# The Pool engine's gather loop: a one-word scratch tensor and a small Pool write with each indirect DMA

A Trainium2 kernel in raw Bass, reviewed for correctness before it was run.

## The reference

~~~python
import numpy as np
import jax
import jax.numpy as jnp
def _softmax(x, axis=-1):
    return jax.nn.softmax(x, axis=axis)
def _gelu(x):
    return jax.nn.gelu(x, approximate=True)
def _silu(x):
    return jax.nn.silu(x)
def _sigmoid(x):
    return jax.nn.sigmoid(x)
def _layernorm(x, axis=-1, eps=1e-05):
    m = jnp.mean(x, axis=axis, keepdims=True)
    v = jnp.var(x, axis=axis, keepdims=True)
    return (x - m) / jnp.sqrt(v + eps)
def _scatter_add(tgt, idx, src, axis=0):
    return tgt.at[idx].add(src)
def _segment_sum(src, seg, n):
    return jax.ops.segment_sum(src, seg, n)
kernel_name = 'mk_gnn_resnorm_d1_gnn_r8_42d599'
def setup_inputs(seed: int=0):
    np.random.seed(seed)
    _w = jnp.asarray
    def _rec_inputs():
        import jax
        import jax.numpy as jnp
        _gk = jax.random.key(seed)
        x = -0.000202 + 1 * jax.random.normal(jax.random.fold_in(_gk, 1), (6250, 128), jnp.float32)
        src = jax.random.randint(jax.random.fold_in(_gk, 2), (100000,), 0, 6250, jnp.int32)
        dst = jnp.minimum((6250 * jax.random.uniform(jax.random.fold_in(_gk, 3), (100000,)) ** 2.0).astype(jnp.int32), 49999)
        _o = jnp.argsort(dst, stable=True)
        src = src[_o]
        dst = dst[_o]
        return (x, src, dst)
    x, src, dst = _rec_inputs()
    def _L0_gnn_setup():
        import jax, jax.numpy as jnp
        import numpy as np
        N_NODES = 6250
        N_EDGES = 100000
        NODE_DIM = 128
        HIDDEN = 256
        def _glorot(key, shape):
            fan_in, fan_out = (shape[0], shape[1])
            lim = np.sqrt(6.0 / (fan_in + fan_out)).astype(np.float32)
            return jax.random.uniform(key, shape, jnp.float32, -lim, lim)
        key = jax.random.key(seed)
        ks = jax.random.split(key, 12)
        node_features = jax.random.normal(ks[0], (N_NODES, NODE_DIM), jnp.float32)
        edge_index = jax.random.randint(ks[1], (2, N_EDGES), 0, N_NODES, jnp.int64)
        return {'node_features': node_features, 'edge_index': edge_index, 'Wm1': _glorot(ks[2], (2 * NODE_DIM, HIDDEN)), 'bm1': jnp.zeros((HIDDEN,), jnp.float32), 'Wm2': _glorot(ks[3], (HIDDEN, HIDDEN)), 'bm2': jnp.zeros((HIDDEN,), jnp.float32), 'Wm3': _glorot(ks[4], (HIDDEN, NODE_DIM)), 'bm3': jnp.zeros((NODE_DIM,), jnp.float32), 'Wn1': _glorot(ks[5], (2 * NODE_DIM, HIDDEN)), 'bn1': jnp.zeros((HIDDEN,), jnp.float32), 'Wn2': _glorot(ks[6], (HIDDEN, NODE_DIM)), 'bn2': jnp.zeros((NODE_DIM,), jnp.float32)}
    _L0_gnn_all = _L0_gnn_setup()
    _L0_gnn_in = {k: v for k, v in _L0_gnn_all.items() if k in ('Wm1', 'bm1', 'Wm2', 'bm2', 'Wm3', 'bm3', 'Wn1', 'bn1', 'Wn2', 'bn2')}
    del _L0_gnn_all
    return {'x': x, 'src': src, 'dst': dst, 'L0_gnn_Wm1': _L0_gnn_in['Wm1'], 'L0_gnn_bm1': _L0_gnn_in['bm1'], 'L0_gnn_Wm2': _L0_gnn_in['Wm2'], 'L0_gnn_bm2': _L0_gnn_in['bm2'], 'L0_gnn_Wm3': _L0_gnn_in['Wm3'], 'L0_gnn_bm3': _L0_gnn_in['bm3'], 'L0_gnn_Wn1': _L0_gnn_in['Wn1'], 'L0_gnn_bn1': _L0_gnn_in['bn1'], 'L0_gnn_Wn2': _L0_gnn_in['Wn2'], 'L0_gnn_bn2': _L0_gnn_in['bn2']}
def reference(x, src, dst, L0_gnn_Wm1, L0_gnn_bm1, L0_gnn_Wm2, L0_gnn_bm2, L0_gnn_Wm3, L0_gnn_bm3, L0_gnn_Wn1, L0_gnn_bn1, L0_gnn_Wn2, L0_gnn_bn2):
    import jax
    import jax.numpy as jnp
    def _L0_gnn_ref(node_features, edge_index, Wm1, bm1, Wm2, bm2, Wm3, bm3, Wn1, bn1, Wn2, bn2):
        import jax, jax.numpy as jnp
        import numpy as np
        N_NODES = 6250
        N_EDGES = 100000
        NODE_DIM = 128
        HIDDEN = 256
        def _glorot(key, shape):
            fan_in, fan_out = (shape[0], shape[1])
            lim = np.sqrt(6.0 / (fan_in + fan_out)).astype(np.float32)
            return jax.random.uniform(key, shape, jnp.float32, -lim, lim)
        num_nodes = node_features.shape[0]
        row, col = (edge_index[0], edge_index[1])
        msg_in = jnp.concatenate([node_features[row], node_features[col]], axis=-1)
        h = jax.nn.relu(msg_in @ Wm1 + bm1)
        h = jax.nn.relu(h @ Wm2 + bm2)
        messages = h @ Wm3 + bm3
        agg = jax.ops.segment_sum(messages, col, num_segments=num_nodes)
        count = jax.ops.segment_sum(jnp.ones((messages.shape[0],), messages.dtype), col, num_segments=num_nodes)
        agg = agg / jnp.clip(count, 1.0)[:, None]
        node_in = jnp.concatenate([node_features, agg], axis=-1)
        upd = jax.nn.relu(node_in @ Wn1 + bn1) @ Wn2 + bn2
        return node_features + upd
    edge_index = jnp.stack([src, dst])
    x = _layernorm(x + _L0_gnn_ref(x, edge_index, L0_gnn_Wm1, L0_gnn_bm1, L0_gnn_Wm2, L0_gnn_bm2, L0_gnn_Wm3, L0_gnn_bm3, L0_gnn_Wn1, L0_gnn_bn1, L0_gnn_Wn2, L0_gnn_bn2), axis=-1)
    return x
_drawn_inputs = setup_inputs
def setup_inputs(seed=0):
    import zlib
    import numpy as np
    out = dict(_drawn_inputs(seed))
    spreads = {'L0_gnn_bm1': (0.0, 0.79),
     'L0_gnn_bm2': (0.0, 0.382),
     'L0_gnn_bm3': (0.0, 0.382),
     'L0_gnn_bn1': (0.0, 0.1),
     'L0_gnn_bn2': (0.0, 0.1)}
    factors = {}
    for name, (base, spread) in spreads.items():
        noise = np.random.default_rng([zlib.crc32(name.encode()), seed]).standard_normal(out[name].shape)
        drawn = base * np.exp(spread * noise) if base else spread * noise
        out[name] = jnp.asarray(drawn.astype(out[name].dtype))
    for name, factor in factors.items():
        out[name] = (out[name] * factor).astype(out[name].dtype)
    return out
~~~

## The kernel before

This version passed the check below.

Parts that the change does not touch are left out, as marked.

~~~python
from contextlib import ExitStack
import numpy as np
import concourse.bass as bass
from concourse import mybir
F32 = mybir.dt.float32
F32R = mybir.dt.float32r
I32 = mybir.dt.int32
I16 = mybir.dt.int16
ALU = mybir.AluOpType
ACT = mybir.ActivationFunctionType
AX = mybir.AxisListType
P = 128
TB = 2
EB = TB * P
U = 4
R = 4
RB = 4
RC = 2
AHEAD = 2
BACK = 5
LAG = AHEAD + 1
XB = 7
XA = 5
SPAN = 64
STRIDE = 96
QUARTER = 32
EPS = 1e-5
WHY = "worked out from nodes' numbers"
def gnn_layer(nc, x, src, dst, Wm1, bm1, Wm2, bm2, Wm3, bm3, Wn1, bn1, Wn2, bn2, out):
    N, D = x.shape
    (E,) = src.shape
    H = Wm1.shape[1]
    KH = H // P
    NW = -(-N // P)
    NLAST = N - (NW - 1) * P
    NBE = -(-E // EB)
    NB = -(-NBE // U) * U
    GR = 4
    BG = NB // GR
    NI = NB // U
    PAD_DST = NW * P - 1
    GW = 4
    NG = -(-NW // GW)
    HC = H + 2
    NFE = (NW * P - 1) // SPAN
    assert D == P and H == 2 * P and BG <= P and NI >= 5 and BACK == U + 1 and NW >= 4 and NW * P > N
    assert NW % GW == 1
    assert NG >= 11 and NW <= 64 and NFE < 128 and U == R and U % RB == 0 and U == 2 * RC
    a_table = nc.dram_tensor("a_table", [NW * P, H], F32, kind="Internal").ap()
    b_table = nc.dram_tensor("b_table", [(NW * P + SPAN) * 2, H], F32, kind="Internal").ap()
    rel_dram = nc.dram_tensor("rel_dram", [NB, EB], I16, kind="Internal").ap()
    mm_dram = nc.dram_tensor("mm_dram", [NB, 2], I32, kind="Internal").ap()
    with ExitStack() as ctx:
        def sb(name, shape, dt):
            return ctx.enter_context(nc.sbuf_tensor(name, shape, dt))
        def sem(name):
            return ctx.enter_context(nc.semaphore(name))
        f_x = sb("f_x", [P, NW, D], F32)
        agg = sb("agg", [P, (NW + 1) * HC], F32)
        iota16 = sb("iota16", [P, TB, P], I16)
        node_half_i = sb("node_half_i", [P, NFE + 1], I32)
        node_half = sb("node_half", [P, NFE + 1], F32)
        first_node = sb("first_node", [P, NW], F32)
        from_quarter = sb("from_quarter", [P, P // QUARTER], F32)
        to_quarter = sb("to_quarter", [P, P // QUARTER], F32)
        src_idx = sb("src_idx", [P, NB * TB], I32)
        dst_col = sb("dst_col", [P, NB * TB], F32)
        words_sp = sb("words_sp", [1, NB], I32)
        words_act = sb("words_act", [1, NB + 2 * U], I32)
        words_pe = sb("words_pe", [1, NB + 2 * U], I32)
        words_dve = sb("words_dve", [1, NB + 2 * U], I32)
        flags_act = sb("flags_act", [1, NI], I32)
        w2 = sb("w2", [P, 2, KH, H], F32R)
        b2_bc = sb("b2_bc", [P, TB, H], F32)
        b3_rows = sb("b3_rows", [P, H], F32R)
        bn2_rows = sb("bn2_rows", [P, D], F32R)
        wc = sb("wc", [P, 2, KH, H], F32R)
        wn2 = sb("wn2", [P, KH, D], F32)
        bn1_col = sb("bn1_col", [P, KH], F32)
        ones2 = sb("ones2", [P, P], F32R)
        ident = sb("ident", [P, P], F32)
        a_edge = sb("a_edge", [P, R * TB, H], F32)
        rel = sb("rel", [P, RC, 2 * EB], I16)
        b_win = sb("b_win", [P, RB, H], F32R)
        b_far = sb("b_far", [P, H], F32R)
        onehot_t = sb("onehot_t", [P, 3, EB], F32R)
        onehot = sb("onehot", [P, U + 1, TB, P], F32R)
        h1 = sb("h1", [P, U, 2, KH * EB], F32R)
        h2_hi = sb("h2_hi", [P, U, TB, HC], F32R)
        h2_lo = sb("h2_lo", [P, U, TB, H], F32R)
        FAR = 2
        FURTHER = U
        WORK = 11910
        work = sb("work", [P, WORK], F32)
        bank = [ctx.enter_context(nc.psum_tensor(f"bank{i}", [P, 512], F32)) for i in range(4)]
        sums = ctx.enter_context(nc.psum_tensor("sums", [P, 1024], F32))
        bank += [sums[:, 0:512], sums[:, 512:1024]]
        bank += [ctx.enter_context(nc.psum_tensor(f"bank{i}", [P, 512], F32)) for i in range(6, 8)]
        SUM = 4
        H2 = (2, 3, 6, 7)
        wab = h1[:, 0, :, :]
        b1_bc = rel[:, :, :].rearrange("p c e -> p (c e)").bitcast(F32)[:, 0:H]
        x_parts = [[h2_lo[:, 2 * k + a, :, :] for a in range(2)] for k in range(2)]
        x_parts += [[h2_hi[:, 2 * k + a, :, 0:H] for a in range(2)] for k in range(2)]
        x_parts += [[h1[:, 3, a, :].rearrange("p (q c) -> p q c", q=2) for a in range(2)]]
        x_parts += [[onehot[:, 2 * a:2 * a + 2, :, :].rearrange("p s t n -> p s (t n)") for a in range(2)]]
        x_parts += [[b_win[:, 2 * a:2 * a + 2, :] for a in range(2)]]
        assert XB == len(x_parts)
        wna = onehot_t[:, 0:2, :]
        class Carve:
            def __init__(self, region, limit):
                self.region, self.at, self.limit = region, 0, limit
            def __call__(self, *shape):
                cols = int(np.prod(shape))
                v = self.region[:, self.at:self.at + cols]
                self.at += cols
                assert self.at <= self.limit, self.at
                if len(shape) == 2:
                    return v.rearrange("p (a b) -> p a b", a=shape[0])
                if len(shape) == 3:
                    return v.rearrange("p (a b c) -> p a b c", a=shape[0], b=shape[1])
                if len(shape) == 4:
                    return v.rearrange("p (a b c d) -> p a b c d", a=shape[0], b=shape[1], c=shape[2])
                return v
        carve = Carve(a_edge[:, :, :].rearrange("p a h -> p (a h)"), R * TB * H)
        edges_in = carve(2 * GR * EB).bitcast(I32)
        carve = Carve(work, WORK)
        hx_more = carve(NW * P)
        a_out = carve(2, GW, H)
        b_out = [v.rearrange("p (w a h) -> p w a h", w=GW, a=2) for v in (
            carve(GW * 2 * H).bitcast(F32R),
            h1[:, 1:3, :, :].rearrange("p s a e -> p (s a e)"),
            a_edge[:, :, :].rearrange("p a h -> p (a h)").bitcast(F32R))]
        wn1 = carve(2, H)
        w3 = carve(KH, D)
        w3_t = carve(KH * P)
        b3_col = carve(2)
        b3_hi, b3_lo = carve(H), carve(H)
        carve = Carve(agg, NW * HC)
        row_quarter = carve(NB).bitcast(I32)
        row_third = carve(NB).bitcast(I32)
        row_start = carve(NB).bitcast(I32)
        row_in = carve(2 * NB).bitcast(I32)
        row_far = carve(NB + 2).bitcast(I32)
        row_more = carve(NB).bitcast(I32)
        row_step, row_end = carve(NB).bitcast(I32), carve(NB).bitcast(I32)
        row_cross, row_half = carve(NB).bitcast(I32), carve(NB).bitcast(I32)
        edges_f = carve(2 * GR, EB)
        rel_win = carve(GR, EB)
        rel16 = carve(GR * EB // 2).bitcast(I16)
        rows_in = carve(D)
        rows_hi = carve(D)
        rows_lo = carve(D)
        minmax = carve(2 * GR)
        minmax_i = carve(2 * GR).bitcast(I32)
        first_quarter = carve(GR).bitcast(I32)
        first_third = carve(GR).bitcast(I32)
        first_start = carve(GR)
        dst_place = carve(GR, EB).bitcast(I32)
        dst_range = carve(GR, EB).bitcast(I32)
        w_stage = carve(4 * H)
        zeros = carve(2 * H)
        carve = Carve(work, WORK)
        hx = [f_x[:, :, :].rearrange("p w d -> p (w d)"), carve(NW * P)]
        x_res = carve(3, GW, D)
        f_cnt, f_rec = carve(2, GW), carve(2, GW)
        f_mean = carve(2, GW, HC)
        f_feat = h2_lo[:, :, :, :].rearrange("p s t h -> p (s t h)").rearrange("p (k c n) -> p k c n", k=2, c=KH)
        f_feat_lo = h1[:, 2:4, :, :]
        f_bn, f_mv = carve(2, GW, 6), carve(2, GW, 2)
        f_ve, f_sd, f_rs, f_nb = carve(2, GW), carve(2, GW), carve(2, GW), carve(2, GW)
        f_row = [h1[:, k, 0, :] for k in range(2)]
        F_ROW, F_UPD = 5, 4
        F_HID = ((2, 3), (6, 7))
        s_w = sem("s_wm1_loaded")
        s_b1 = sem("s_bm1_loaded")
        s_rows = sem("s_bn2_loaded")
        s_b2 = sem("s_b2_loaded")
        s_w2in = sem("s_w2_loaded")
        s_wn = sem("s_wn1_loaded")
        s_bn1 = sem("s_bn1_loaded")
        s_w3 = sem("s_w3_loaded")
        s_w3t = sem("s_w3_transposed")
        s_w3c = sem("s_w3_t_copied")
        s_wcp = sem("s_w3_wn1_product")
        s_wcc = sem("s_w3_wn1_copied")
        s_b3 = sem("s_b3_parts")
        s_w2s = sem("s_w2_split")
        s_edges = sem("s_edges_loaded")
        s_pad = sem("s_padding_set")
        s_zeros = sem("s_ident_zeroed")
        s_half = sem("s_half_nodes")
        s_const = sem("s_constants")
        s_wz = sem("s_words_zeroed")
        s_hi = sem("s_weights_hi")
        s_lo = sem("s_bias_parts")
        s_split = sem("s_weights_split")
        s_wnas = sem("s_wn1_split")
        s_efd = sem("s_dst_as_float")
        s_efs = sem("s_src_as_float")
        s_mm = sem("s_min_max")
        s_wi = sem("s_min_max_int")
        s_rel = sem("s_edges_relative_to_windows")
        s_rel16 = sem("s_edges_relative_to_nodes")
        s_scr = sem("s_min_max_stored")
        s_scr_rel = sem("s_relative_stored")
        s_row = sem("s_rows_loaded")
        s_rw = sem("s_words_made")
        s_fl = sem("s_flags_made")
        s_et = sem("s_edges_transposed")
        s_ec = sem("s_edge_columns")
        s_x = [sem(f"s_x_loaded{g}") for g in range(NG)]
        s_xz = sem("s_last_x_zeroed")
        s_xt = sem("s_x_transposed")
        s_xh = sem("s_x_hi")
        s_xl = sem("s_x_lo")
        s_pa = sem("s_a_product")
        s_pb = sem("s_b_product")
        s_ac = sem("s_a_copied")
        s_as = [sem(f"s_a_stored{k}") for k in range(2)]
        s_bh = sem("s_b_hi")
        s_bl = sem("s_b_lo")
        s_bs = [sem(f"s_b_stored{k}") for k in range(3)]
        s_hx = sem("s_hx_product")
        s_hxa = sem("s_hx_copied")
        s_bz = sem("s_b_end_stored")
        s_zero = sem("s_agg_zeroed")
        s_g = [sem(f"s_gathered{k}") for k in range(R)]
        s_rc = [sem(f"s_rel_loaded{c}") for c in range(RC)]
        s_bw = [sem(f"s_b_win_loaded{c}") for c in range(RB)]
        s_bf = sem("s_b_far_loaded")
        s_ot = [sem(f"s_onehot_t_made{k}") for k in range(U)]
        s_otf = sem("s_far_onehot_t_made")
        s_ex = sem("s_expanded")
        s_exf = sem("s_far_expanded")
        s_h1h = sem("s_h1_hi")
        s_h1l = [sem(f"s_h1_lo{k}") for k in range(U)]
        s_w2 = sem("s_last_h2_product")
# ... lines 239 to 286 left out
        TWICE = (XA, XA + 3)
# ... lines 288 to 290 left out
        X_LAST = [NG - 1, NG - 2, NG - 3]
        assert x_groups(NG) == sorted(X_LAST) and all(g >= XB + x for x in range(NG - 3) for g in (XB + x,)
                                                      if x not in x_groups(g))
        X_ORDER = [k for k in range(NG - 3)] + X_LAST
# ... lines 295 to 298 left out
        BOTH = (NG - 4) // 3 * 3
# ... lines 300 to 342 left out
        ACT_TOP = PAD_DST + 2**13 * NFE
        PE_TOP = NFE + 128 * (NW - 1) + 2**13
        DVE_TOP = 255 + 256 + 512 * NFE + 2**16 * (NW - 1) + 2**22
# ... lines 346 to 352 left out
                if rows:
                    loads.append((n, g, 0, rows, EB))
            if E % EB:
                loads.append((n, GR - 1, rows, 1, E % EB))
        NPAIR = pair(NG - 1, (size(NG - 1) + 1) // 2 - 1)
        block = ctx.enter_context(nc.Block())
        @block.sync
        def _(sp):
            def load_x(g):
                if g < NG - 1:
                    sp.dma_start(f_x[:, g * GW:(g + 1) * GW, :].rearrange("p n d -> p (n d)"), node_rows(x, g)
                                 ).then_inc(s_x[g], 16)
                else:
                    sp.wait_ge(s_xz, 1)
                    sp.dma_start(f_x[0:NLAST, NW - 1, :], x[N - NLAST:N, :]).then_inc(s_x[g], 16)
            load_x(0)
            sp.dma_start(w_stage[:, 0:2 * H].rearrange("p (k h) -> p k h", k=2),
                         Wm1.rearrange("(k p) h -> p k h", p=P)).then_inc(s_w, 16)
            load_x(1)
            sp.dma_start(b1_bc, bm1.partition_broadcast(P)).then_inc(s_b1, 16)
            load_x(2)
            sp.wait_ge(s_pad, 2)
            for n, g, row, rows, edges in loads:
                at, e0 = (n * GR + g) * EB, (g * BG + row) * EB
                sp.dma_start(edges_in[row:row + rows, at:at + edges],
                             (dst, src)[n][e0:e0 + rows * edges].rearrange("(b e) -> b e", e=edges)
                             ).then_inc(s_edges, 16)
            load_x(3)
            sp.dma_start(wn1[:, :, :], Wn1.rearrange("(k p) d -> p k d", p=P)).then_inc(s_wn, 16)
            load_x(4)
            sp.dma_start(w_stage[:, 2 * H:4 * H].rearrange("p (k h) -> p k h", k=2),
                         Wm2.rearrange("(k p) h -> p k h", p=P)).then_inc(s_w2in, 16)
            sp.dma_start(rows_in[0:2, :], bn2.partition_broadcast(2)).then_inc(s_rows, 16)
            for k in range(KH):
                sp.dma_start(bn1_col[:, k:k + 1], bn1[k * P:(k + 1) * P].rearrange("(p o) -> p o", o=1)
                             ).then_inc(s_bn1, 16)
            for g in range(5, NG):
                load_x(g)
            for t in range(TB):
                sp.dma_start(b2_bc[:, t, :], bm2.partition_broadcast(P)).then_inc(s_b2, 16)
            sp.dma_start(w3[:, :, :], Wm3.rearrange("(k p) d -> p k d", p=P)).then_inc(s_w3, 16)
            for k in range(2):
                sp.dma_start(b3_col[:, k:k + 1], bm3.rearrange("(p o) -> p o", o=1)).then_inc(s_w3, 16)
            sp.dma_start(wn2[:, :, :], Wn2.rearrange("(k p) d -> p k d", p=P)).then_inc(s_fw, 16)
            sp.wait_ge(s_const, 8)
            sp.dma_start(b_table[NW * P * 2:(NW * P + SPAN) * 2, :].rearrange("(p a) h -> p (a h)", a=2),
                         zeros[0:SPAN, :]).then_inc(s_bz, 16)
            def last_pair(g):
                return pair(g, (size(g) + 1) // 2 - 1)
            for g in range(1, NG + 1):
                k = g - 1
                sp.wait_ge(s_ac, last_pair(k))
                sp.dma_start(node_rows(a_table, k), a_out[:, k % 2, 0:size(k), :].rearrange("p n h -> p (n h)")
                             ).then_inc(s_as[k % 2], 16)
                for k in b_groups(g):
                    sp.wait_ge(s_bl, last_pair(k))
                    sp.dma_start(node_rows(b_table, k, 2),
                                 b_out[b_at(k)][:, 0:size(k), :, :].rearrange("p n a h -> p (n a h)").bitcast(F32)
                                 ).then_inc(s_bs[b_at(k)], 16)
                if g == 3:
                    sp.wait_ge(s_wi, 1)
                    for j in range(GR):
                        sp.dma_start(mm_dram[j * BG:(j + 1) * BG, :], minmax_i[0:BG, 2 * j:2 * j + 2]
                                     ).then_inc(s_scr, 16)
                if g == 4:
                    sp.wait_ge(s_scr, 16 * GR)
                    sp.dma_start(row_in[0:1, :], mm_dram.rearrange("(o b) c -> o (b c)", o=1)).then_inc(s_row, 16)
                if g == 5:
                    sp.wait_ge(s_rel16, 1)
                    for j in range(GR):
                        sp.dma_start(rel_dram[j * BG:(j + 1) * BG, :],
                                     rel16[0:BG, j * EB:(j + 1) * EB]).then_inc(s_scr_rel, 16)
            sp.wait_ge(s_scr_rel, 16 * GR)
            sp.wait_ge(s_bz, 16)
            for k in range(2):
                sp.wait_ge(s_as[k], 16 * ((NG + 1 - k) // 2))
            for k in range(3):
                sp.wait_ge(s_bs[k], 16 * b_uses(k, NG))
            sp.wait_ge(s_rw, 11)
            def body(i):
                first = load_words(sp, words_sp, i * U, U, PAD_DST)
                for k in range(U):
                    if there(i, k - RB):
                        sp.wait_ge(s_ex, i * U + (k - RB + (2 if k % 2 == 0 else 1)))
                    if k % 2 == 0:
                        sp.dma_start(rel[:, k // 2, :].rearrange("p (b e) -> p b e", b=2),
                                     rel_dram[bass.ds(i * U + k, 2), :].partition_broadcast(P)
                                     ).then_inc(s_rc[k // 2], 16)
                    if there(i, k):
                        sp.dma_start(b_win[:, k % RB, :].bitcast(F32),
                                     b_table[bass.ds(first[k] * 2, P), :]).then_inc(s_bw[k % RB], 16)
            bodies(sp, body)
            def load_x_again(g):
                if g < NG - 1:
                    sp.dma_start(x_res[:, g % 3, :, :].rearrange("p n d -> p (n d)"), node_rows(x, g)
                                 ).then_inc(s_xr[g % 3], 16)
                else:
                    sp.dma_start(x_res[0:NLAST, g % 3, 0, :], x[N - NLAST:N, :]).then_inc(s_xr[g % 3], 16)
            for g in range(3):
                load_x_again(g)
            for g in range(NG):
                if size(g + 3):
                    sp.wait_ge(s_fy, g + 1)
                    load_x_again(g + 3)
                sp.wait_ge(s_fo, g + 1)
                if g < NG - 1:
                    sp.dma_start(node_rows(out, g), f_out(g).rearrange("p n d -> p (n d)")).then_inc(s_fst[g % 2], 16)
                else:
                    sp.dma_start(out[N - NLAST:N, :], f_out(g)[0:NLAST, 0, :]).then_inc(s_fst[g % 2], 16)
            for k in range(2):
                sp.wait_ge(s_fst[k], 16 * ((NG + 1 - k) // 2))
        @block.gpsimd
        def _(pool):
            pool.memset(ident[:, :], 0.0).then_inc(s_zeros, 1)
            pool.wait_ge(s_zeros, 1)
            pool.affine_select(out=ident[:, :], in_=ident[:, :], compare_op=ALU.not_equal, fill=1.0,
                               base=0, pattern=[[-1, P]], channel_multiplier=1).then_inc(s_const, 1)
            pool.memset(edges_in[:, (GR - 1) * EB:GR * EB], PAD_DST).then_inc(s_pad, 1)
            pool.memset(edges_in[:, (2 * GR - 1) * EB:2 * GR * EB], 0).then_inc(s_pad, 1)
            pool.memset(f_x[:, NW - 1, :], 0.0).then_inc(s_xz, 1)
            pool.memset(ones2[:, :].bitcast(F32), 0.0).then_inc(s_zeros, 1)
            for rows in (b3_rows, bn2_rows):
                pool.memset(rows[:, :].bitcast(F32), 0.0).then_inc(s_zeros, 1)
            pool.wait_ge(s_zeros, 4)
            pool.memset(ones2[0:2, :].bitcast(F32), 1.0).then_inc(s_const, 1)
            pool.memset(h2_hi[:, :, :, H:HC].bitcast(F32), 1.0).then_inc(s_const, 1)
            pool.iota(node_half_i[:, :], pattern=[[P, NFE + 1]], base=0, channel_multiplier=1,
                      allow_small_or_imprecise_dtypes=True).then_inc(s_const, 1)
            pool.iota(first_node[:, :], pattern=[[P, NW]], base=0, channel_multiplier=0,
                      allow_small_or_imprecise_dtypes=True).then_inc(s_const, 1)
            pool.iota(iota16[:, :, :], pattern=[[0, TB], [1, P]], base=0, channel_multiplier=0,
                      allow_small_or_imprecise_dtypes=True).then_inc(s_const, 1)
            pool.memset(zeros[:, :], 0.0).then_inc(s_const, 1)
            pool.memset(from_quarter[:, :], 1.0).then_inc(s_mask, 1)
            pool.memset(to_quarter[:, :], 1.0).then_inc(s_mask, 1)
            pool.wait_ge(s_mask, 2)
            pool.affine_select(out=from_quarter[:, :], in_=from_quarter[:, :], compare_op=ALU.is_ge, fill=0.0,
                               base=0, pattern=[[-QUARTER, P // QUARTER]], channel_multiplier=1).then_inc(s_mask, 1)
            pool.affine_select(out=to_quarter[:, :], in_=to_quarter[:, :], compare_op=ALU.is_ge, fill=0.0,
                               base=-1, pattern=[[QUARTER, P // QUARTER]], channel_multiplier=-1).then_inc(s_mask, 1)
            pool.memset(words_act[0:1, :], 0).then_inc(s_wz, 1)
            pool.memset(words_pe[0:1, :], 0).then_inc(s_wz, 1)
            pool.memset(words_dve[0:1, :], 0).then_inc(s_wz, 1)
            pool.memset(row_step[0:1, :], 2).then_inc(s_wz, 1)
            pool.memset(row_far[0:1, :], 0).then_inc(s_const, 1)
            pool.wait_ge(s_edges, 16 * len(loads))
            pool.tensor_copy(edges_f[0:BG, GR:2 * GR, :],
                             edges_in[0:BG, GR * EB:2 * GR * EB].rearrange("p (g e) -> p g e", g=GR)
                             ).then_inc(s_efs, 1)
            dst_f = edges_f[0:BG, 0:GR, :]
            pool.tensor_copy(dst_f, edges_in[0:BG, 0:GR * EB].rearrange("p (g e) -> p g e", g=GR)).then_inc(s_efd, 1)
            pool.wait_ge(s_et, 2 * GR)
            pool.wait_ge(s_scr_rel, 16 * GR)
            pool.wait_ge(s_bz, 16)
            pool.wait_ge(s_w2s, 1)
            pool.wait_ge(s_fl, 1)
            pool.wait_ge(s_rw, 11)
            pool.memset(agg[:, :], 0.0).then_inc(s_zero, 1)
            for k in range(2):
                pool.wait_ge(s_as[k], 16 * ((NG + 1 - k) // 2))
            pool.wait_ge(s_bs[2], 16 * b_uses(2, NG))
            pool.wait_ge(s_ec, GR)
            for b in range(NBE):
                if b >= R:
                    pool.wait_ge(s_ex, b - R + 1)
                for t in range(TB):
                    pool.indirect_dma_start(a_edge[:, b % R * TB + t, :], None, a_table,
                                            bass.IndirectOffsetOnAxis(ap=src_idx[:, b * TB + t:b * TB + t + 1],
                                                                      axis=0)
                                            ).then_inc(s_g[b % R], 16)
            pool.wait_ge(s_w2, LAG)
            for k in range(2):
                pool.memset(f_row[k].bitcast(F32), 0.0).then_inc(s_frz, 1)
        @block.scalar
        def _(act):
            act.wait_ge(s_w, 16)
            act.copy(wab[:, 0, :], w_stage[:, 0:2 * H]).then_inc(s_hi, 1)
            def edge_columns(n, col):
                for g in range(GR):
                    act.wait_ge(s_et, n * GR + g // 2 * 2 + 2)
                    act.copy(col[:, g * BG * TB:(g + 1) * BG * TB].rearrange("p (b t) -> p t b", t=TB),
                             bank[6 + g // 2][:, g % 2 * TB * BG:(g % 2 + 1) * TB * BG]
                             .rearrange("p (t b) -> p t b", t=TB)).then_inc(s_ec, 1)
            def b_hi(k):
                n = size(k)
                for q in range((n + 1) // 2):
                    m = min(n - 2 * q, 2)
                    act.wait_ge(s_pb, pair(k, q))
                    if q == 0 and b_uses(b_at(k), k):
                        act.wait_ge(s_bs[b_at(k)], 16 * b_uses(b_at(k), k))
                    if q == 0 and k == 2:
                        act.wait_ge(s_efs, 1)
                        act.wait_ge(s_efd, 1)
                        act.wait_ge(s_wrap, 1)
                    act.copy(b_out[b_at(k)][:, 2 * q:2 * q + m, 0, :],
                             bank[4 + q][:, 0:m * H].rearrange("p (w h) -> p w h", h=H)).then_inc(s_bh, 1)
            def copy_hx(k):
                n = size(k)
                act.wait_ge(s_hx, x_nth(k))
                for h, to in enumerate((hx[0], hx_more)):
                    act.activation(to[:, k * GW * P:(k * GW + n) * P], bank[x_banks(k)[h]][:, 0:n * P],
                                   ACT.Identity, bias=bn1_col[:, h:h + 1]).then_inc(s_hxa, 1)
            for g in range(NG + 1):
                n = size(g)
                if n:
                    act.wait_ge(s_xt, g + 1)
                    if g >= XB:
                        act.wait_ge(s_hx, g - XB + 1)
                    act.copy(x_part(g, 0), in_pairs(bank[g % 2], n)).then_inc(s_xh, 1)
                if g == 3:
                    act.wait_ge(s_wn, 16)
                    act.copy(wna[:, 0, :], wn1[:, 0, :]).then_inc(s_hi, 1)
                if g == 4:
                    edge_columns(0, src_idx)
                if g == 5:
                    act.wait_ge(s_w2in, 16)
                    act.copy(w2[:, 0, :, :].rearrange("p k h -> p (k h)"), w_stage[:, 2 * H:4 * H]
                             ).then_inc(s_hi, 1)
                    act.wait_ge(s_rows, 16)
                    act.copy(rows_hi[0:2, :].bitcast(F32R), rows_in[0:2, :]).then_inc(s_hi, 1)
                    act.wait_ge(s_bn1, 16 * KH)
                if g == 7:
                    edge_columns(1, dst_col)
                if g < NG:
                    for k in x_groups(g)[0:1]:
                        copy_hx(k)
                for k in b_groups(g):
                    b_hi(k)
                if g < NG:
                    for k in x_groups(g)[1:2]:
                        copy_hx(k)
            for k in X_LAST:
                copy_hx(k)
            act.wait_ge(s_b2, 32)
            act.wait_ge(s_hxa, 2 * NG)
            act.wait_ge(s_fl, 1)
            more = act.alloc_register("far_rows_act")
            act.reg_mov(more, 1)
            def load_far(word):
                with act.If(word > 2**13 - 1):
                    with act.Fori(1, within(word >> 13, 1, NFE) + 1) as j:
                        act.wait_ge(s_exf, more)
                        act.reg_add(more, more, 1)
                        node = within((word & (2**13 - 1)) + j * SPAN, 0, NW * P)
                        act.dma_start(b_far[:, :].bitcast(F32), b_table[bass.ds(node * 2, P), :]
                                      ).then_inc(s_bf, 16)
            def put_b2(k):
                act.copy(bank[H2[k % U]][:, :], b2_bc[:, :, :].rearrange("p t h -> p (t h)"))
            def body(i):
                if isinstance(i, int) and i == 0:
                    load_far(load_words(act, words_act, 0, 1, ACT_TOP)[0])
                far = load_words(act, flags_act, i, 1, NFE)[0]
                for k in steps(i):
                    if there(i, k):
                        if isinstance(i, int) and U * i + k < LAG:
                            put_b2(k)
                        act.wait_ge(s_ex, i * U + (k + 1))
                        act.activation(h1[:, k % U, 0, :], bank[k % 2][:, :], ACT.Relu).then_inc(s_h1h, 1)
                        if there(i, k - U):
                            act.wait_ge(s_h2l[k % U], nth(i, k - U))
                        if not isinstance(i, int) or U * i + k >= LAG:
                            put_b2(k)
                    if there(i, k - LAG):
                        if among_last(i, k - LAG, LAG):
                            act.wait_ge(s_w2, nth_last(i, k - LAG, LAG))
                        act.activation(h2_hi[:, (k - LAG) % U, :, 0:H],
                                       bank[H2[(k - LAG) % U]][:, :].rearrange("p (t h) -> p t h", t=TB),
                                       ACT.Relu).then_inc(s_h2h, 1)
                    if there(i, k) and there(i, k + 1):
                        with act.If(far > 0):
                            load_far(load_words(act, words_act, i * U + (k + 1), 1, ACT_TOP)[0])
            bodies(act, body)
            def put_hx(g):
                for h in range(KH):
                    act.copy(bank[F_HID[g % 2][h]][:, 0:size(g) * P],
                             hx[h][:, g * GW * P:(g * GW + size(g)) * P]).then_inc(s_fse, 1)
            act.wait_ge(s_hxa, 2 * NG)
            act.wait_ge(s_fm, 1)
            put_hx(0)
            for g in range(NG + 4):
                n = size(g)
                if n:
                    act.wait_ge(s_fmt, g + 1)
                    if g >= 2:
                        act.wait_ge(s_fh, g - 1)
                    for h in range(KH):
                        act.copy(f_feat[:, g % 2, h, 0:n * P], bank[h][:, 0:n * P]).then_inc(s_fc, 1)
                    if g == 0:
                        act.wait_ge(s_frz, 2)
                    act.copy(f_row[g % 2][0:2, 0:n * P], bank[F_ROW][0:2, 0:n * P]).then_inc(s_fr, 1)
                n = size(g - 1)
                if n:
                    act.wait_ge(s_fh, g)
                    for h in range(KH):
                        act.activation(f_hid(g - 1, h), bank[F_HID[(g - 1) % 2][h]][:, 0:n * P],
                                       ACT.Relu).then_inc(s_fhr, 1)
                if size(g + 1):
                    if g >= 1:
                        act.wait_ge(s_fhr, 2 * g)
                    put_hx(g + 1)
                n, k = size(g - 4), (g - 4) % 2
                if n and not by_dve(g - 4):
                    act.wait_ge(s_fnb, g - 3)
                    for w in range(n):
                        ins = act.activation(f_out(g - 4)[:, w, :], f_y(g - 4)[:, w * D:(w + 1) * D], ACT.Identity,
                                             bias=f_nb[:, k, w:w + 1], scale=f_rs[:, k, w:w + 1])
                    ins.then_inc(s_fo, 1)
                n = size(g - 3)
                if n:
                    act.wait_ge(s_fe, g - 2)
                    act.activation(f_sd[:, (g - 3) % 2, 0:n], f_ve[:, (g - 3) % 2, 0:n], ACT.Sqrt).then_inc(s_fs, 1)
        @block.vector
        def _(dve):
            dve.wait_ge(s_hi, 1)
            dve.tensor_tensor(wab[:, 1, :], w_stage[:, 0:2 * H], wab[:, 0, :].bitcast(F32), ALU.subtract
                              ).then_inc(s_split, 1)
            def make_bn2_rows():
                dve.wait_ge(s_const, 8)
                dve.wait_ge(s_hi, 4)
                dve.tensor_tensor(rows_lo[0:2, :], rows_in[0:2, :], rows_hi[0:2, :], ALU.subtract
                                  ).then_inc(s_lo, 1)
                dve.wait_ge(s_lo, 1)
                dve.tensor_scalar(rows_hi[0:2, :], rows_hi[0:2, :], ident[0:2, 0:1], None, ALU.mult
                                  ).then_inc(s_lo, 1)
                dve.wait_ge(s_lo, 2)
                dve.scalar_tensor_tensor(bn2_rows[0:2, :], rows_lo[0:2, :], ident[0:2, 1:2], rows_hi[0:2, :],
                                         ALU.mult, ALU.add).then_inc(s_split, 1)
            def half_nodes():
                dve.tensor_single_scalar(node_half_i[:, :], node_half_i[:, :], 1, ALU.arith_shift_right
                                         ).then_inc(s_half, 1)
                dve.wait_ge(s_half, 1)
                dve.tensor_copy(node_half[:, :], node_half_i[:, :]).then_inc(s_half, 1)
            def split_w2():
                dve.wait_ge(s_hi, 3)
                dve.tensor_tensor(w2[:, 1, :, :].rearrange("p k h -> p (k h)"), w_stage[:, 2 * H:4 * H],
                                  w2[:, 0, :, :].rearrange("p k h -> p (k h)").bitcast(F32), ALU.subtract
                                  ).then_inc(s_w2s, 1)
            dst_f = edges_f[0:BG, 0:GR, :]
            def first_and_last():
                dve.wait_ge(s_efd, 1)
                dve.tensor_single_scalar(dst_place[0:BG, :, :].rearrange("p g e -> p (g e)"),
# ... lines 694 to 1276 left out
_INS = ["x", "src", "dst"] + ["L0_gnn_" + n for n in
                              ("Wm1", "bm1", "Wm2", "bm2", "Wm3", "bm3", "Wn1", "bn1", "Wn2", "bn2")]
def kernel(**inputs):
# ... lines 1280 to 1284 left out
    for name in _INS:
        a = np.ascontiguousarray(inputs[name])
        arrays[f"in_{name}"] = a
        args.append(nc.dram_tensor(f"in_{name}", a.shape, mybir.dt.from_np(a.dtype), kind="ExternalInput").ap())
    shape = inputs["x"].shape
    args.append(nc.dram_tensor("out_0", shape, F32, kind="ExternalOutput").ap())
# ... lines 1291 to 1294 left out
~~~

## The change

Every gather of `a_table` rows on the Pool queue is now followed by a tiny Pool compute instruction, so that descriptor generation for one gather is separated from the next by real engine work. The write goes to a new private word, `pool_word`, which no other code uses. The edge pipeline, its semaphores and the numbers it computes are meant to stay as they were.

~~~diff
--- before.py
+++ after.py
@@ -64,8 +64,9 @@
         from_quarter = sb("from_quarter", [P, P // QUARTER], F32)
         to_quarter = sb("to_quarter", [P, P // QUARTER], F32)
         src_idx = sb("src_idx", [P, NB * TB], I32)
         dst_col = sb("dst_col", [P, NB * TB], F32)
+        pool_word = sb("pool_word", [1, 1], I32)
         words_sp = sb("words_sp", [1, NB], I32)
         words_act = sb("words_act", [1, NB + 2 * U], I32)
         words_pe = sb("words_pe", [1, NB + 2 * U], I32)
         words_dve = sb("words_dve", [1, NB + 2 * U], I32)
@@ -519,8 +520,9 @@
                     pool.indirect_dma_start(a_edge[:, b % R * TB + t, :], None, a_table,
                                             bass.IndirectOffsetOnAxis(ap=src_idx[:, b * TB + t:b * TB + t + 1],
                                                                       axis=0)
                                             ).then_inc(s_g[b % R], 16)
+                    pool.memset(pool_word[0:1, :], 0)
             pool.wait_ge(s_w2, LAG)
             for k in range(2):
                 pool.memset(f_row[k].bitcast(F32), 0.0).then_inc(s_frz, 1)
         @block.scalar
~~~

## The check

The check is the build for the chip, then a run in the instruction-level simulator with its race detector on. The run must end, and the outputs must be finite and agree with the reference within bounds. The ways it can end:

A. it passes
B. a data race: two accesses to the same memory (SBUF, PSUM or DRAM) that nothing orders, a PSUM bank conflict among them
C. a semaphore race: a wait that different increments can meet, or an increment or clear that is not ordered with a wait and can change what the wait sees
D. deadlock or hang: instructions wait on each other for ever, whether the build finds the cycle, the simulator stops, or the run times out
E. NaN or inf turns up in an output or on the way
F. wrong values: finite, but they differ from the reference by more than the check allows
G. a read of memory that was never written or still holds another tile's data, or an access out of bounds
H. the build refuses the kernel: no space, an operand or instruction that the hardware rules do not allow, or a check of the builder such as low-precision accumulation
I. the chip stops the program with an error

## The review, before the run

The change adds one SBUF tensor, `pool_word = sb("pool_word", [1, 1], I32)`. It also adds one instruction, `pool.memset(pool_word[0:1, :], 0)`, inside the `for t in range(TB)` loop after each `pool.indirect_dma_start`.

**Space.** Here N = 6250, E = 100000, NW = 49, NB = 392 and NFE = 97.
- The largest tensors per partition are `agg` 51600 bytes, `work` 47640, `f_x` 25088 and `h1` 16384.
- All `sb(...)` tensors shown sum to about 209100 bytes. With 32-byte rounding the total is near 209300.
- The Trainium skill's SBUF page gives 224 KiB per partition less 16 KiB of descriptor scratch, which is 212992 bytes. About 3.6 KiB is left, so a padded 4-byte tensor fits.
- `WORK = 11910` is sized by its carve (11906 columns), not by what SBUF has left.
- If later tensors move by 4 bytes, they remain aligned to their element size. No view depends on a coarser alignment.

**Legality.** An I32 memset of one element on partition 0 is an ordinary Pool instruction. It touches no PSUM. `words_act` and `row_far` are cleared in the same form.

**Semaphores.** The memset neither increments nor waits.
- `s_g[b % R]` still receives two increments of 16 per batch.
- `pool.wait_ge(s_ex, b - R + 1)` is unchanged, and NBE = 391 batches are still issued.
- No count changes and no new wait cycle is possible. The memset can only delay the next gather.

**Gather buffers.** `a_edge` slot reuse is still held by `s_ex`. `src_idx` is still complete through `pool.wait_ge(s_ec, GR)`. The values cannot change, because `pool_word` is never read and aliases nothing. For the same reason there is no uninitialised read.

**Ordering of the new writes.** This is the doubtful place. The loop runs 391 × 2 = 782 memsets, all to the same four bytes.
- Within one `b` the order is gather t=0, memset, gather t=1, memset.
- The first memset has no `.then_inc`, and Pool waits for nothing before the second. Only program order separates two writes to one address.
- Between batches, `s_ex` comes from the consumer of the gathered rows. It does not directly announce a memset's completion. For the first four batches, `if b >= R` skips even that wait, so eight memsets follow each other with no wait at all.

The rest of the kernel does not rely on program order for hazards within Pool or within the scalar engine:
- Pool zeroes `ones2`, runs `pool.wait_ge(s_zeros, 4)`, and only then writes `ones2[0:2, :]`. That is a write after a write on Pool itself.
- `ident` is handled the same way before its `affine_select`.
- The scalar engine waits on its own `s_fhr` before `put_hx(g + 1)` overwrites a bank that it has just read.
- It also waits on its own `s_hxa` before the loop starts writing banks.

These self-waits cost time in a tuned kernel, which suggests that the race detector asks for a completion edge even inside one engine. The GPSIMD page says that completion gates whatever waits on an instruction's semaphore and does not hold back the next Pool instruction.

On the chip the pair is probably harmless. Partition 0 belongs to one Q7 core, and both writes store 0. A detector that tracks accesses and completion edges considers neither the value nor the core. If it accepts program order for a write after a write on one engine, the version passes unchanged.

**Numerics.** These are untouched.

The place that deserves the least trust is the repeated unsignalled memset of `pool_word`. The first pair, at b = 0 with t = 0 and t = 1, would be reported first.

Chances: A 0.40, B 0.53, C 0.01, D 0.01, E 0.005, F 0.01, G 0.01, H 0.02, I 0.005.

Forecast: B

## The result

The version failed with a data race.

~~~text
RaceCondition: Single-core race (core 0)
WRITE(pool_word) without proper synchronization with prior op WRITE(pool_word) which is Pool instruction #33, but this WRITE is only synchronized with Pool instructions through #30.
Prior Instruction I-449 :  PL Memset out=[dt.int32@pool_word_set:[[1, 1], [1, 1]]] mode=Const constant=0 
Current Instruction I-453 :  PL Memset out=[dt.int32@pool_word_set:[[1, 1], [1, 1]]] mode=Const constant=0 
~~~

## The repair

A later version passed the same check. Against the failing version:

~~~diff
--- before.py
+++ after.py
@@ -59,19 +59,19 @@
         agg = sb("agg", [P, (NW + 1) * HC], F32)
         iota16 = sb("iota16", [P, TB, P], I16)
         node_half_i = sb("node_half_i", [P, NFE + 1], I32)
         node_half = sb("node_half", [P, NFE + 1], F32)
         first_node = sb("first_node", [P, NW], F32)
         from_quarter = sb("from_quarter", [P, P // QUARTER], F32)
         to_quarter = sb("to_quarter", [P, P // QUARTER], F32)
         src_idx = sb("src_idx", [P, NB * TB], I32)
         dst_col = sb("dst_col", [P, NB * TB], F32)
-        pool_word = sb("pool_word", [1, 1], I32)
+        pool_word = sb("pool_word", [1, NB * TB], I16)
         words_sp = sb("words_sp", [1, NB], I32)
         words_act = sb("words_act", [1, NB + 2 * U], I32)
         words_pe = sb("words_pe", [1, NB + 2 * U], I32)
         words_dve = sb("words_dve", [1, NB + 2 * U], I32)
         flags_act = sb("flags_act", [1, NI], I32)
         w2 = sb("w2", [P, 2, KH, H], F32R)
         b2_bc = sb("b2_bc", [P, TB, H], F32)
         b3_rows = sb("b3_rows", [P, H], F32R)
         bn2_rows = sb("bn2_rows", [P, D], F32R)
@@ -515,19 +515,19 @@
             pool.wait_ge(s_ec, GR)
             for b in range(NBE):
                 if b >= R:
                     pool.wait_ge(s_ex, b - R + 1)
                 for t in range(TB):
                     pool.indirect_dma_start(a_edge[:, b % R * TB + t, :], None, a_table,
                                             bass.IndirectOffsetOnAxis(ap=src_idx[:, b * TB + t:b * TB + t + 1],
                                                                       axis=0)
                                             ).then_inc(s_g[b % R], 16)
-                    pool.memset(pool_word[0:1, :], 0)
+                    pool.memset(pool_word[0:1, b * TB + t:b * TB + t + 1], 0)
             pool.wait_ge(s_w2, LAG)
             for k in range(2):
                 pool.memset(f_row[k].bitcast(F32), 0.0).then_inc(s_frz, 1)
         @block.scalar
         def _(act):
             act.wait_ge(s_w, 16)
             act.copy(wab[:, 0, :], w_stage[:, 0:2 * H]).then_inc(s_hi, 1)
             def edge_columns(n, col):
                 for g in range(GR):
~~~

## Which parts matter

Each of these was run through the same check:

- only the part of the repair at lines 68 to 68 (from `pool_word = sb("pool_word", [1, 1], I32)`) of the failing version: failed with a data race, as before
- only the part of the repair at lines 524 to 524 (from `pool.memset(pool_word[0:1, :], 0)`) of the failing version: was refused by the build ("IndexError: slice (Some(1), Some(2), None) for dimension 1 is out of range [0, 1] for [1, 1] /   line 1293, in kernel: gnn_layer(nc, *args) /   line 465, in gnn_layer: @block.gpsimd")

## Why

**The fault.** The change puts one write in the gather loop:

`pool.memset(pool_word[0:1, :], 0)`

The tensor behind it holds a single element: `pool_word = sb("pool_word", [1, 1], I32)`. The loop makes NBE × TB = 391 × 2 = 782 trips, so 782 memsets write the same four bytes.

None of these memsets carries a `.then_inc`, and inside the loop no semaphore announces that one of them has finished. Within one `b`, Pool issues the gather for t=0, a memset, the gather for t=1 and another memset. There is no wait between the two memsets. The gathers increment `s_g[b % R]`, but Pool does not wait on that semaphore between the two.

The only wait inside the loop, `pool.wait_ge(s_ex, b - R + 1)`, is skipped for the first four batches. Later it stands once per `b`, before the t loop, so it cannot order the t=0 memset before the t=1 memset of the same batch.

**The message.** Both operations it prints are Pool memsets of `pool_word_set:[[1, 1], [1, 1]]`. The prior one is Pool instruction #33, and the current write is "only synchronized with Pool instructions through #30". Waits already passed therefore cover Pool's work up to #30, and nothing covers #33. Program order on one engine did not count as an order between the two writes.

Which trip of the loop #33 belongs to is not settled, because what the tool counts as a Pool instruction is not shown.

**The repair.** It has two lines, and both are needed:
- `pool_word = sb("pool_word", [1, NB * TB], I16)` makes room for 392 × 2 = 784 elements.
- `pool.memset(pool_word[0:1, b * TB + t:b * TB + t + 1], 0)` gives each trip its own element. The largest index is 390 × 2 + 1 = 781, inside 784.

The runs of the parts agree with this. With only the tensor enlarged, `pool_word[0:1, :]` writes the whole row on every trip, the writes still overlap, and the race remains. With only the index changed, the build refuses the slice 1 to 2 of a tensor of shape [1, 1].

Together the lines cure the fault by removing the shared bytes. They add no ordering, but no two memsets of `pool_word` now touch the same element, so none is required.

**What is open.** The runs do not test the dtype change from I32 to I16 apart from the size. It halves the row to 1568 bytes. An I32 row would take 3136 bytes, which by the review's figure of about 3.6 KiB left would also fit; this is not run. Keeping the single word, with a `.then_inc` on each memset and a Pool wait before the next, would supply the missing order; this is also not run.

## On a chip

Harm on a chip is unlikely: every write stores 0 into the same word, and the code shown never reads `pool_word`, so neither order nor overlap can change an output. By the Trainium skill's GPSIMD Engine Reference, partition 0 belongs to one Q7 core, and the hazard described there is a read of partitions that a different core wrote. This rests on that page and the code; no chip run is shown.

## The review in hindsight

The forecast was right, and so was the cause. The deciding step was "The first memset has no `.then_inc`, and Pool waits for nothing before the second. Only program order separates two writes to one address."

The review then judged whether program order would be accepted by reading how the kernel treats itself, and left 0.40 on the other answer. Pool zeroes `ones2`, runs `pool.wait_ge(s_zeros, 4)`, and only then writes `ones2[0:2, :]`. That is a write after a write on the same engine with a semaphore between, and the message confirms that the check wants such an edge.

It also kept the chip apart from the checker, noting that equal values and a single core do not matter to a detector that tracks accesses and completions.

One statement goes beyond what the run shows: that the pair at b = 0 "would be reported first". The message names #33 and #30 but no trip, so this is neither confirmed nor refuted. The 0.40 left on A reflects a real gap, since no rule printed before the run said outright how the detector treats two writes on one engine.

## What to carry to other kernels

When a dummy or padding instruction is added inside a loop, check its destination as carefully as real data: a scratch word written on every trip is a write after a write, even if nobody reads it and the value never changes. In this check, program order on one engine did not order two such writes. Separate bytes removed the conflict here; a completion semaphore that is waited on before the next write is another way to look for, though it was not run in this case. Look at how the same kernel already guards repeated writes on that engine. A wait there that seems unnecessary is evidence of what the race detector demands.
